# A change to a kernel

A Trainium2 kernel in raw Bass. Each change is traced through the code before it is run; then its result is given, and at the end why.

## The inputs

From the reference program:

~~~python
kernel_name = 'mk_xattn_ffn_d1_seqx_r4_f5fc03'
~~~

The reference program's inputs, by name, type and shape:

~~~text
x: float32 [8, 256, 512]
ctx_2048: float32 [8, 256, 512]
L0_xattn_Wi: float32 [1536, 16]
L0_xattn_bi: float32 [16]
L0_xattn_Wf: float32 [1536, 16]
L0_xattn_bf: float32 [16]
L0_xattn_ln_scale: float32 [512]
L0_ffn_gate_up_packed: int32 [2816, 64]
L0_ffn_gate_up_scales: float16 [4, 2816]
L0_ffn_down_packed: int32 [512, 176]
L0_ffn_down_scales: float16 [11, 512]
~~~

## The kernel

This version passes the check below. Parts that the changes do not touch are left out, as marked.

~~~python
from contextlib import ExitStack
import concourse.bass as bass
from concourse import mybir
F32 = mybir.dt.float32
F16 = mybir.dt.float16
I32 = mybir.dt.int32
ALU = mybir.AluOpType
ACT = mybir.ActivationFunctionType
AX = mybir.AxisListType
P = 128
B, S, E, NH = 8, 256, 512, 16
DH = E // NH
PAIRS = B // 2
TT = 2 * S // P
KT = E // P
HG = P // DH
I = 1408
FT = I // P
# ... lines 19 to 24 stand in the diff
EPS = 1e-6
FP4_SCALE = 16384.0
SIGN_MASK = 0x80008000 - (1 << 32)
MAGN_MASK = 0x0E000E00
VAR_MAX = 1e38
RSQRT_START = float(0x5F3759DF)
PARTS = ((0, 1), (2,), (3,))
GROWS = DH + NH
SPARE = 19
TURNS = (*range(KT, 2 * KT), *range(KT))
SCORES_AT = [1, 3, 5, 7, 9, 11, 13, 15]
EXPS = {h - 2: u for u, h in enumerate(SCORES_AT) if u}
# ... lines 37 to 42 stand in the diff
DN_PREP = {6: range(4), 7: range(4, 8), 8: range(8, FT)}
SPREAD = {SCORES_AT[1] + 3: 2, SCORES_AT[3] + 3: 3}
class Chain:
    def __init__(self, eng, sem):
        self.eng, self.sem, self.per, self.n, self.base = eng, sem, None, 0, 0
    def start(self, p):
        if self.per is None and self.n:
            self.per = self.n
        self.base = 0 if self.per is None else p * self.per
        self.n = 0
    def inc(self, ins):
        ins.then_inc(self.sem, 1)
        self.n += 1
    def wait(self):
        self.eng.wait_ge(self.sem, self.base + self.n)
    def link(self, ins):
        self.inc(ins)
        self.wait()
def xattn_ffn(nc, x, ctx, Wi, bi, Wf, bf, ln_scale, gu_packed, gu_scales, dn_packed, dn_scales, out):
# ... lines 62 to 64 left out
    negm_dram = nc.dram_tensor("negm_dram", (2 * NH, S), F32, kind="Internal").ap()
    es = ExitStack()
    with es:
        def sb(name, shape, dt=F32):
            return es.enter_context(nc.sbuf_tensor(name, shape, dt))
        def sem(name):
            return es.enter_context(nc.semaphore(name))
        ident = sb("ident", [P, P])
        ident16 = sb("ident16", [P, P], F16)
        neghalf = sb("neghalf", [P, TT])
        bias_col = sb("bias_col", [GROWS, 1])
        ln_row = sb("ln_row", [P, E])
        w_gate = sb("w_gate", [P, 3 * KT, GROWS])
        gu_val = sb("gu_val", [P, GU, KT, P], F16)
        w_down = sb("w_down", [P, FT, E])
        gu_scale = sb("gu_scale", [P, KT * GU])
        dn_scale = sb("dn_scale", [P, FT * KT])
        sc_raw = sb("sc_raw", [KT * GU, P], F16)
        dsc_raw = sb("dsc_raw", [FT * KT, P], F16)
        x_sb = sb("x_sb", [P, TT, E])
        x_res = sb("x_res", [P, TT, E])
        ctx_sb = sb("ctx_sb", [P, TT, E])
        tok = sb("tok", [P, TT, NH, DH + 1])
        xT = sb("xT", [P, 2 * KT, TT * P])
# ... lines 89 to 95 stand in the diff
        hT = sb("hT", [P, FT, TT * P])
        gates = negm[0:NH, 0].rearrange("q h s -> q (h s)").rearrange("q (g s) -> q g s", g=2)
        am = negm[0:NH, 1].rearrange("q h s -> q (h s)").rearrange("q (g s) -> q g s", g=2)
        lf = negm[0:NH, 2:4].rearrange("q u h s -> q (u h s)").rearrange("q (g s) -> q g s", g=4)
        nm = sb("nm", [NH, TT * P])
        aT = sb("aT", [P, 2, 2 * NH])
        floor = sb("floor", [P, 2, 2, NH])
        bst = sb("bst", [P, 2, TT, 6])
        mv = sb("mv", [P, 2, TT, 2])
        vv = sb("vv", [P, 2, TT])
        rs = sb("rs", [P, 2, TT])
        rk = sb("rk", [P, TT])
        vmean = sb("vmean", [P, 2, TT * NH])
        hn = sb("hn", [P, 4, TT * NH])
        hr = sb("hr", [P, TT * NH])
        ssq = sb("ssq", [P, TT])
        ms = sb("ms", [P, TT])
        yr = sb("yr", [P, TT])
# ... lines 114 to 128 left out
        yn = tok[:].rearrange("p a b c -> p a (b c)")[:, :, 0:E]
        osq = dmat[:].rearrange("p a b c d -> p (a b c d)")[:, 0:TT * E].rearrange(
            "p (g d) -> p g d", d=DH)
        pf = es.enter_context(nc.psum_tensor("pf", [P, 4, 512], F32))
        pq = es.enter_context(nc.psum_tensor("pq", [P, 3, 512], F32))
        po = es.enter_context(nc.psum_tensor("po", [P, 512], F32))
        pm = pq[:, 2]
# ... lines 136 to 139 left out
        def bank(q, h, g):
            if spare(q, h):
                return pq[:, g] if g < 3 else po[:]
# ... lines 143 to 145 left out
        def bank_y(p, n):
            if isinstance(p, int) and p == 0:
                return pq[:, n % 2]
            return pq[:, 2] if n % 2 == 0 else po[:]
# ... lines 150 to 158 left out
        const_ready = sem("const_ready")
# ... lines 160 to 178 left out
        v_ready = sem("v_ready")
# ... lines 180 to 183 left out
        gT_done = sem("gT_done")
        absf_ready = sem("absf_ready")
        softp_ready = sem("softp_ready")
        nm_ready = sem("nm_ready")
        am_ready = sem("am_ready")
        back_done = sem("back_done")
        aT_ready = sem("aT_ready")
# ... lines 191 to 196 stand in the diff
        pv_done = sem("pv_done")
        o_read = sem("o_read")
        osq_ready = sem("osq_ready")
        oscaled = sem("oscaled")
        hvar_ready = sem("hvar_ready")
        ols_ready = sem("ols_ready")
        x1_ready = sem("x1_ready")
# ... lines 204 to 210 left out
        t_ready = sem("t_ready")
        tsum_ready = sem("tsum_ready")
        acc_ready = sem("acc_ready")
# ... lines 214 to 218 left out
        ms_ready = sem("ms_ready")
        yr_ready = sem("yr_ready")
        o_ready = sem("o_ready")
        def take_wait(eng):
            eng.sem_inc(waits_taken, 1)
        block = es.enter_context(nc.Block())
        @block.sync
# ... lines 226 to 231 stand in the diff
                sp.dma_start(ctx_sb[:], ctx_pairs[p]).then_inc(s_ctx, 16)
            def load_xg(p, q):
                if q is not None:
                    sp.wait_ge(acc_ready, 4 * FT * q + 4 * FT)
                elif p > 0:
                    sp.wait_ge(dn32_ready, 4 * KT)
                sp.dma_start(xg, x_pairs[p]).then_inc(s_xg, 16)
            def load_x(p):
                sp.dma_start(x_sb[:], x_pairs[p]).then_inc(s_x, 16)
            def keep_residual(q):
                sp.wait_ge(yn_ready, q + 1)
                take_wait(sp)
                sp.wait_ge(x1_ready, 4 * q + 4)
                take_wait(sp)
                sp.dma_start(x_res[:], x_sb[:]).then_inc(s_res, 16)
                sp.wait_ge(s_res, 16 * q + 16)
                take_wait(sp)
            def spread_negm(p):
                sp.wait_ge(nm_ready, p + 1)
                take_wait(sp)
                sp.wait_ge(am_ready, 2 * p + 2)
                take_wait(sp)
                if not (isinstance(p, int) and p == 0):
                    sp.wait_ge(exp_done, UNITS * p)
                sp.dma_start(negm_dram.rearrange("(b h) s -> h b s", b=2),
                             nm[:].rearrange("h (b s) -> h b s", b=2)).then_inc(s_nm, 16)
                sp.wait_ge(s_nm, 16 * p + 16)
                take_wait(sp)
                load_units(range(1))
                sp.wait_ge(back_done, p + 1)
                take_wait(sp)
                load_units(range(1, 4))
            def late_negm(p):
                for u in range(4, UNITS):
                    sp.wait_ge(exp_done, UNITS * p + u - 3)
                    load_units((u,))
            def load_units(units):
                for u in units:
                    hg, b = u // 2, u % 2
                    r = b * NH + hg * HG
                    sp.dma_start(negm[:, u % 4].rearrange("q h s -> q (h s)"),
                                 negm_dram[r:r + HG, :].rearrange("h s -> (h s)").partition_broadcast(P)
                                 ).then_inc(s_negm[u % 4], 16)
            def store(q, tiles):
                for tt in tiles:
                    sp.wait_ge(o_ready, TT * (q + 1) + tt + 1)
                    sp.dma_start(out_pairs[q][:, tt], x_res[:, tt]).then_inc(s_out, 16)
                if tt == TT - 1:
                    sp.wait_ge(s_out, 16 * TT * q + 16 * TT)
                    take_wait(sp)
            def iteration(p, q, n):
                if q is not None:
# ... lines 284 to 293 stand in the diff
                if n is not None:
                    spread_negm(n)
                if q is not None:
                    store(q, range(2, TT))
            load_xg(0, None)
            load_ctx(0)
            for i, w in enumerate((Wi, Wf)):
                sp.dma_start(w_gate[:, :, i * DH:i * DH + NH], w.rearrange("(k q) h -> q k h", q=P)
                             ).then_inc(s_const, 16)
            for i, v in enumerate((bi, bf)):
                sp.dma_start(bias_col[i * DH:i * DH + NH], v.rearrange("(h o) -> h o", o=1)
# ... lines 305 to 318 left out
        def _(pool):
            def setup():
                pool.memset(ident[:], 0.0).then_inc(const_ready, 1)
                pool.wait_ge(const_ready, 1)
                pool.affine_select(out=ident[:], in_=ident[:], compare_op=ALU.not_equal, fill=1.0, base=0,
                                   pattern=[[-1, P]], channel_multiplier=1).then_inc(const_ready, 1)
                pool.wait_ge(const_ready, 2)
                pool.tensor_copy(ident16[:], ident[:]).then_inc(const_ready, 1)
                pool.memset(neghalf[:], -0.5).then_inc(const_ready, 1)
# ... lines 328 to 334 stand in the diff
            def centre_v(p):
                pool.wait_ge(vmean_ready, p + 1)
                pool.wait_ge(s_ctx, 16 * p + 16)
                if not (isinstance(p, int) and p == 0):
                    pool.wait_ge(pv_done, UNITS * p)
                for tt in range(TT):
                    m = vmean[:, 1, tt * NH:(tt + 1) * NH].unsqueeze(2).to_broadcast([P, NH, DH])
                    pool.tensor_tensor(v_sb[:, tt, :, 0:DH],
                                       ctx_sb[:, tt].rearrange("q (h d) -> q h d", d=DH), m, ALU.add
                                       ).then_inc(v_ready, 1)
# ... lines 345 to 355 stand in the diff
                for tt in range(TT):
                    pool.wait_ge(osq_ready, 2 * p + 1 + tt // 2)
                    o = tok[:, tt, :, 0:DH]
                    pool.tensor_tensor(o, o, ln_row[:].rearrange("q (h d) -> q h d", d=DH), ALU.mult
                                       ).then_inc(ols_ready, 1)
                pool.wait_ge(s_x, 16 * p + 16)
                for tt in range(TT):
                    pool.wait_ge(oscaled, TT * p + tt + 1)
                    xt = x_sb[:, tt].rearrange("q (h d) -> q h d", d=DH)
                    pool.tensor_tensor(xt, xt, tok[:, tt, :, 0:DH], ALU.add).then_inc(x1_ready, 1)
# ... lines 366 to 368 left out
            def sum_t(q, h):
                pool.wait_ge(t_ready, 4 * FT * q + 2 * h + 2)
                t = ffn[:, 2 * (h % 2)]
                pool.tensor_tensor(t, t, ffn[:, 2 * (h % 2) + 1], ALU.add).then_inc(tsum_ready, 1)
            def gated(q, j):
                pool.wait_ge(acc_ready, 4 * FT * q + 4 * j + 4)
                pool.wait_ge(gg_ready, FT * q + j + 1)
                pool.tensor_tensor(hT[:, j], ffn[:, 6 + j % 2], th[:, j % 2], ALU.mult
                                   ).then_inc(h_ready, 1)
            def down(q, part):
                pool.wait_ge(ms_ready, 3 * q + part + 1)
                c = slice(PARTS[part][0], PARTS[part][-1] + 1)
# ... lines 381 to 425 left out
        @block.scalar
        def _(act):
            chain = Chain(act, act_g)
            def read_xT(p, half):
                for m in range(half * KT, half * KT + KT):
                    n = TURNS[m]
# ... lines 432 to 438 stand in the diff
                act.wait_ge(absf_ready, p + 1)
                chain.link(act.activation(lf[:, 1], lf[:, 0], ACT.Exp, scale=-1.0))
                act.activation(lf[:, 2], lf[:, 1], ACT.Ln, bias=1.0).then_inc(softp_ready, 1)
            def floors(p):
                act.wait_ge(aT_ready, p + 1)
                if not (isinstance(p, int) and p == 0):
                    act.wait_ge(hvar_ready, p)
# ... lines 446 to 451 stand in the diff
                act.wait_ge(aT_ready, p + 1)
                if u >= 2:
                    act.wait_ge(pv_done, UNITS * p + u - 1)
                elif not (isinstance(p, int) and p == 0):
# ... lines 456 to 466 stand in the diff
                act.wait_ge(pv_done, UNITS * p + u + 1)
                act.activation(tok[:, 2 * b:2 * b + 2, hg * HG:(hg + 1) * HG, :].rearrange(
                                   "q c h d -> q c (h d)"),
# ... lines 470 to 476 stand in the diff
                               ).then_inc(osq_ready, 1)
            def read_yT(p):
                for n in range(KT):
                    act.wait_ge(yT_done, KT * p + n + 1)
                    if n == 0 and not (isinstance(p, int) and p == 0):
                        act.wait_ge(pu_done, 8 * FT * p)
                    act.activation(yT[:, 0, n], bank_y(p, n), ACT.Copy).then_inc(yh_ready, 1)
            def scale_t(q, h):
                o = h // 2 + h % 2 * FT
                if h >= 2:
                    act.wait_ge(acc_ready, 4 * FT * q + 2 * h - 3)
                for g in range(2):
                    act.wait_ge(pu_done, 8 * FT * q + 4 * h + g + 1)
                    act.activation(ffn[:, 2 * (h % 2) + g], bank(q, h, g), ACT.Copy,
                                   scale=gu_scale[:, g * GU + o:g * GU + o + 1]).then_inc(t_ready, 1)
            def tanh(q, j):
                act.wait_ge(acc_ready, 4 * FT * q + 4 * j + 2)
# ... lines 494 to 524 left out
            def iteration(p, q, n):
                for h in range(GU):
                    if q is not None:
                        scale_t(q, h)
                    elif h % 2 == 0 and h > 0:
# ... lines 530 to 573 left out
            iteration(None, PAIRS - 1, None)
        @block.tensor
        def _(pe):
            def turn_x(p, half):
                first = isinstance(p, int) and p <= 1
                for m in range(half * KT, half * KT + KT):
                    n = TURNS[m]
# ... lines 581 to 587 stand in the diff
                        pe.wait_ge(xn_ready, p + 1)
                    if m >= 2:
                        pe.wait_ge(xT_read, 2 * KT * p + m - 1)
                    for tt in range(TT):
                        c = slice((n % KT) * P, (n % KT + 1) * P)
                        src = xg[:, tt, c] if n < KT else ctx_sb[:, tt, c]
                        last = pe.transpose(pq[:, m % 2, tt * P:(tt + 1) * P], src, ident[:])
                    last.then_inc(xT_done, 1)
            def gate_sums(p):
# ... lines 597 to 599 left out
                elif not (isinstance(p, int) and p == 1):
                    pe.wait_ge(yh_ready, KT * p)
                    pe.wait_ge(yl_ready, KT * p)
                for k in range(2 * KT):
                    last = pe.matmul(pm[0:GROWS, :], w_gate[:, k], xT[:, k], start=(k == 0), stop=(k == 2 * KT - 1))
                last.then_inc(g_done, 1)
            def turn_back(p):
                pe.wait_ge(am_ready, 2 * p + 2)
                take_wait(pe)
                for w in range(2):
                    for c in range(2):
                        for b in range(2):
# ... lines 612 to 632 stand in the diff
                    pe.wait_ge(acc_ready, 4 * FT * q + 2)
                if u == 0:
                    pe.wait_ge(v_ready, TT * p + TT)
                if u > 0:
                    pe.wait_ge(o_read, UNITS * p + u)
# ... lines 638 to 657 stand in the diff
                    if n >= 2:
                        pe.wait_ge(yh_ready, KT * p + n - 1)
                        pe.wait_ge(yl_ready, KT * p + n - 1)
                    for tt in range(TT):
                        last = pe.transpose(bank_y(p, n)[:, tt * P:(tt + 1) * P],
                                            yn[:, tt, n * P:(n + 1) * P], ident[:])
                    last.then_inc(yT_done, 1)
            def ffn_up(q, h):
                if h == 0:
                    pe.wait_ge(yh_ready, KT * q + KT)
                    pe.wait_ge(yl_ready, KT * q + KT)
# ... lines 669 to 679 stand in the diff
                        pass
                    elif prev < 0 or spare(q, prev) != spare(q, h):
                        pe.wait_ge(o_ready, TT * q + g + 1)
                    elif g < 2:
                        pe.wait_ge(t_ready, 4 * FT * q + 2 * prev + 1 + g)
                    else:
                        pe.wait_ge(acc_ready, 4 * FT * q + 2 * prev - 1 + g)
                    for part in range(2):
                        last = pe.matmul(bank(q, h, g), gu_val[:, h // 2 + h % 2 * FT, g], yT[:, part, g],
                                         start=(part == 0), stop=(part == 1))
                    last.then_inc(pu_done, 1)
            def down(q, tt, js):
                if tt == 0 and js[0] == 0:
                    pe.wait_ge(t_ready, 4 * FT * (q + 1) - 2)
                if tt == 2 and js[0] == 0:
                    pe.wait_ge(acc_ready, 4 * FT * (q + 1) - 2)
                for j in js:
                    if tt == 0:
                        pe.wait_ge(h_ready, FT * q + j + 1)
                    last = pe.matmul(pf[:, tt], hT[:, j, tt * P:(tt + 1) * P], w_down[:, j],
                                     start=(j == 0), stop=(j == FT - 1))
                if js[-1] == FT - 1:
                    last.then_inc(dn_done, 1)
            def prepare(j):
                if j == 0:
                    pe.wait_ge(const_ready, 6)
# ... lines 706 to 709 left out
                for n in GU_PREP.get(j, ()):
# ... lines 711 to 715 left out
                    for o in range(2):
                        for g in range(KT):
                            k = (o * KT + g) * P
                            last = pe.transpose(
# ... lines 720 to 722 left out
                    last.then_inc(gut_done, 1)
                for n in DN_PREP.get(j, ()):
# ... lines 725 to 729 left out
                    for o in range(KT):
                        last = pe.transpose(
                            pf[:, n % 4, o * P:(o + 1) * P],
                            dn_f32[:, o, n * P:(n + 1) * P],
                            ident[:])
                    last.then_inc(dnt_done, 1)
            def iteration(p, q, n):
                for h in range(GU):
                    if q is not None:
                        ffn_up(q, h)
                    elif h % 2 == 0 and h > 0:
                        prepare(h // 2)
                    if p is not None:
                        if q is None and h in VALUES and VALUES[h] + 1 < UNITS:
# ... lines 744 to 751 stand in the diff
                    down(q, 2, range(5))
                if n is not None:
                    turn_x(n, 0)
                if p is not None and q is not None:
                    turn_y(p)
                if n is not None:
# ... lines 758 to 770 left out
            pe.wait_ge(const_ready, 6)
# ... lines 772 to 783 left out
        def _(dve):
            g1, g2, po_steps = Chain(dve, dve_g1), Chain(dve, dve_g2), Chain(dve, dve_p)
            def stats(chain, src, k, tt):
                chain.link(dve.bn_stats(bst[:, k, tt], src))
                take_wait(dve)
                chain.inc(dve.bn_aggr(mv[:, k, tt], bst[:, k, tt]))
            def norm1_sums(p):
# ... lines 791 to 794 left out
                g1.wait()
                dve.tensor_scalar(vv[:, 0], mv[:, 0, :, 1], EPS_LN, None, ALU.add).then_inc(var1_ready, 1)
            def norm1(p):
                dve.wait_ge(rstd1_ready, p + 1)
                for tt in range(TT):
                    last = dve.tensor_scalar(xg[:, tt], xg[:, tt], mv[:, 0, tt, 0:1], rs[:, 0, tt:tt + 1],
                                             ALU.subtract, ALU.mult)
                last.then_inc(xn_ready, 1)
            def v_means(p):
                dve.wait_ge(s_ctx, 16 * p + 16)
                g1.link(dve.tensor_reduce(vmean[:, 0], ctx_sb[:].rearrange("q t (h d) -> q (t h) d", d=DH),
                                       AX.X, ALU.add))
                dve.tensor_scalar(vmean[:, 1], vmean[:, 0], -1.0 / DH, None, ALU.mult).then_inc(vmean_ready, 1)
# ... lines 808 to 816 stand in the diff
            def gate_rows(p):
                g2.start(p)
                dve.wait_ge(g_done, p + 1)
                if isinstance(p, int) and p == 0:
                    dve.wait_ge(s_const, 16 * 7)
                f = slice(DH, DH + NH)
                g2.link(dve.tensor_scalar(gates[:, 1], pm[f, :], bias_col[f], None, ALU.add))
                dve.scalar_tensor_tensor(lf[:, 0], gates[:, 1], -1.0, gates[:, 1], ALU.mult, ALU.max
                                         ).then_inc(absf_ready, 1)
                g2.link(dve.tensor_scalar(gates[:, 0], pm[0:NH, :], bias_col[0:NH], None, ALU.add))
            def scans(p):
                dve.wait_ge(softp_ready, p + 1)
                g2.link(dve.scalar_tensor_tensor(lf[:, 3], gates[:, 1], 0.0, lf[:, 2], ALU.min, ALU.subtract))
                batches = slice(0, S), slice(S, 2 * S)
                for b in batches:
                    g2.inc(dve.tensor_tensor_scan(lf[:, 1, b], lf[:, 3, b], lf[:, 3, b], 0.0, ALU.add, ALU.min))
                g2.wait()
                ins = dve.tensor_tensor(am[:, 0], gates[:, 0], lf[:, 1], ALU.subtract)
                ins.then_inc(am_ready, 1)
                dve.wait_ge(am_ready, 2 * p + 1)
                for b in batches:
                    g2.inc(dve.tensor_tensor_scan(lf[:, 2, b], am[:, 0, b], am[:, 0, b], -3.0e38,
                                                  ALU.max, ALU.max))
                g2.wait()
# ... lines 841 to 846 stand in the diff
                dve.wait_ge(back_done, p + 1)
                dve.tensor_copy(aT[:].rearrange("q c n -> q (c n)"), pm[:, 0:4 * NH]).then_inc(aT_ready, 1)
            def products(p, u, blks):
# ... lines 850 to 864 stand in the diff
                                       ALU.max))
                link(dve.tensor_scalar(hn[:, 1], hn[:, 1], EPS, None, ALU.add))
                link(dve.tensor_tensor(hn[:, 2], hn[:, 1], hn[:, 1], ALU.mult))
                dve.wait_ge(osq_ready, 2 * p + 2)
                link(dve.tensor_reduce(hn[:, 0], osq, AX.X, ALU.add))
                link(dve.tensor_scalar(hn[:, 1], hn[:, 0], 1.0 / DH, None, ALU.mult))
                dve.scalar_tensor_tensor(hn[:, 3], hn[:, 2], EPS, hn[:, 1], ALU.mult, ALU.add
# ... lines 872 to 876 left out
                link(dve.tensor_scalar(hr[:].bitcast(I32), hn[:, 0].bitcast(I32), -1.0, RSQRT_START,
                                       ALU.mult, ALU.add))
                for _ in range(3):
                    link(dve.tensor_tensor(hn[:, 0], hr[:], hr[:], ALU.mult))
                    link(dve.scalar_tensor_tensor(hn[:, 1], hn[:, 0], -0.5, hn[:, 3], ALU.mult, ALU.mult))
                    link(dve.scalar_tensor_tensor(hr[:], hn[:, 1], 1.5, hr[:], ALU.add, ALU.mult))
                for tt in range(TT):
                    dve.wait_ge(ols_ready, TT * p + tt + 1)
                    o = tok[:, tt, :, 0:DH]
                    r = hr[:, tt * NH:(tt + 1) * NH].unsqueeze(2).to_broadcast([P, NH, DH])
                    dve.tensor_tensor(o, o, r, ALU.mult).then_inc(oscaled, 1)
            def norm2_sums(p):
# ... lines 889 to 891 left out
                po_steps.wait()
                dve.tensor_scalar(vv[:, 1], mv[:, 1, :, 1], EPS_LN, None, ALU.add).then_inc(var2_ready, 1)
            def norm2(p):
                dve.wait_ge(rstd2_ready, p + 1)
                po_steps.link(dve.tensor_scalar(rk[:], rs[:, 1], PX, None, ALU.mult))
                for tt in range(TT):
                    last = dve.tensor_scalar(yn[:, tt].rearrange("q (w i h) -> q w h i", i=4, h=2),
                                             x_sb[:, tt].rearrange("q (w h i) -> q w h i", i=4, h=2),
                                             mv[:, 1, tt, 0:1], rk[:, tt:tt + 1], ALU.subtract, ALU.mult)
                last.then_inc(yn_ready, 1)
            def low_yT(p):
                for n in range(KT):
                    dve.wait_ge(yh_ready, KT * p + n + 1)
                    dve.tensor_tensor(yT[:, 1, n], bank_y(p, n), yT[:, 0, n], ALU.subtract
                                      ).then_inc(yl_ready, 1)
            def ffn_up(q, h, p, u):
                j, w = h // 2, h % 2
                o = j + w * FT
                if u is not None:
                    products(p, u, (0,))
                acc = ffn[:, 4 + 2 * w + j % 2]
                if w == 1 and j >= 2:
                    dve.wait_ge(h_ready, FT * q + j - 1)
                dve.wait_ge(tsum_ready, 2 * FT * q + h + 1)
# ... lines 916 to 929 stand in the diff
                                         ALU.add, ALU.mult).then_inc(gg_ready, 1)
            def down(q, part):
                tiles = PARTS[part]
                c = slice(tiles[0], tiles[-1] + 1)
                dve.wait_ge(ss_ready, TT * q + tiles[-1] + 1)
                dve.tensor_scalar(ms[:, c], ssq[:, c], 1.0 / E, EPS, ALU.mult, ALU.add).then_inc(ms_ready, 1)
                dve.wait_ge(yr_ready, 3 * q + part + 1)
                dve.wait_ge(s_res, 16 * q + 16)
                for tt in tiles:
                    dve.scalar_tensor_tensor(x_res[:, tt], pf[:, tt], yr[:, tt:tt + 1], x_res[:, tt],
                                             ALU.mult, ALU.add).then_inc(o_ready, 1)
# ... lines 941 to 945 left out
            def decode(words, dst, a, bb, i):
# ... lines 947 to 950 left out
                                           ALU.bitwise_and))
                else:
                    step(dve.tensor_scalar(bb, words, 3, MAGN_MASK, ALU.logical_shift_right,
                                           ALU.bitwise_and))
                step(dve.tensor_tensor(dst(i), a, bb, ALU.bitwise_or))
                if i == 3:
# ... lines 957 to 963 stand in the diff
                dve.wait_ge(s_words, 32)
                o = slice(j * FT, (j + 1) * FT)
                a, bb = (bits[:, k * FT * NW:(k + 1) * FT * NW].rearrange("q (o w) -> q o w", o=FT)
                         for k in range(2))
                for i in range(4):
                    decode(gu_words[:, o], lambda i: gu_bits[:, o, :, i], a, bb, i)
            def prepare_down(j):
# ... lines 971 to 980 left out
                for i in range(4):
                    s = dn_scale[:].rearrange("q (g o) -> q g o", o=KT)[:, :, o]
                    dve.tensor_tensor(
                        dn_f32[:, o].rearrange("q (g w h i) -> q i g w h", g=FT, h=2, i=4)[:, i],
                        dn_fp4[:, o, i], s.unsqueeze(2).unsqueeze(3).to_broadcast([P, FT, 16, 2]),
                        ALU.mult).then_inc(dn32_ready, 1)
            def iteration(p, q, n):
# ... lines 988 to 1007 stand in the diff
                    gate_rows(n)
                    norm2(p)
                    scans(n)
                    low_yT(p)
# ... lines 1012 to 1017 stand in the diff
                if p is not None:
                    post(p)
                if n is not None:
                    norm1_sums(n)
                if p is not None:
                    norm2_sums(p)
# ... lines 1024 to 1028 left out
                if n is not None:
                    v_means(n)
# ... lines 1031 to 1045 left out
            v_means(0)
# ... lines 1047 to 1062 left out
def kernel(**inputs):
# ... lines 1064 to 1073 left out
    args.append(nc.dram_tensor("out_0", (B, S, E), F32, kind="ExternalOutput").ap())
# ... lines 1075 to 1077 left out
~~~

## The check

Each version is built for the chip and then run in the instruction-level simulator with its race detector on. The run must end, and the outputs must be finite and agree with the reference within bounds. A version can fail by a data race, a semaphore race, a deadlock, NaN or inf, wrong values, a read of memory that it has not written, or a refusal by the build. The simulator fills memory that was never written with NaN and refuses most reads of bytes that still belong to an earlier tile.

## Change 1, to the kernel above

~~~diff
--- before.py
+++ after.py
@@ -19,6 +19,7 @@
 GU = 2 * FT
 NW = E // 8
 DW = I // 8
+BLKS = 2
 UNITS = 2 * KT
 PX = 1024.0
 EPS_LN = 1e-5
@@ -37,6 +38,7 @@
 SCORES = {h: u for u, h in enumerate(SCORES_AT)}
 VALUES = {h + 1: u for u, h in enumerate(SCORES_AT)}
 READ_O = {h + 2: u for u, h in enumerate(SCORES_AT)}
+ADD = VALUES
 SQUARES = {16: 0, 18: 1}
 ALONE = 17
 GU_PREP = {0: range(5), 1: range(5, 7), 2: range(7, 9), 3: range(9, FT)}
@@ -89,7 +91,12 @@
         v_sb = sb("v_sb", [P, TT, NH, DH + 1])
         q_diag = sb("q_diag", [P, 2, HG, TT * P])
         negm = sb("negm", [P, 4, HG, S])
-        dmat = sb("dmat", [P, 2, 3, HG, P])
+        dmat = sb("dmat", [P, 2, BLKS, HG, P])
+        vw = sb("vw", [P, 2, HG, DH + 1])
+        state = sb("state", [P, 2, HG, DH + 1])
+        own_rows = sb("own_rows", [P, HG, DH + 1])
+        later = sb("later", [P, 2, HG, DH + 1])
+        decay = sb("decay", [P, 2, NH])
         yT = sb("yT", [P, 2, KT, TT * P], F16)
         ffn = sb("ffn", [P, 8, TT * P])
         th = sb("th", [P, 2, TT * P])
@@ -191,6 +198,11 @@
         floor_ready = sem("floor_ready")
         qdiag_ready = sem("qdiag_ready")
         qk_done = sem("qk_done")
+        vw_ready = sem("vw_ready")
+        st_done = sem("st_done")
+        state_ready = sem("state_ready")
+        later_ready = sem("later_ready")
+        o_whole = sem("o_whole")
         exp_done = sem("exp_done")
         mask_done = sem("mask_done")
         prod_done = sem("prod_done")
@@ -226,6 +238,8 @@
         def _(sp):
             def load_ctx(p):
                 if not (isinstance(p, int) and p == 0):
+                    sp.wait_ge(st_done, UNITS * p)
+                    take_wait(sp)
                     sp.wait_ge(xT_done, 2 * KT * p)
                     take_wait(sp)
                     sp.wait_ge(v_ready, TT * p)
@@ -284,10 +298,12 @@
                     keep_residual(q)
                 if p is not None:
                     load_x(p)
+                    late_negm(p)
+                    if q is None:
+                        load_xg(n, q)
                     if n is not None:
                         load_ctx(n)
-                    late_negm(p)
-                if n is not None:
+                if n is not None and q is not None:
                     load_xg(n, q)
                 if q is not None:
                     store(q, range(2))
@@ -328,7 +344,16 @@
                 pool.memset(v_sb[:, :, :, DH:DH + 1], 1.0).then_inc(const_ready, 1)
                 pool.memset(q_diag[:], 0.0).then_inc(const_ready, 1)
                 pool.memset(w_gate[:, :, NH:DH], 0.0).then_inc(const_ready, 1)
-                pool.wait_ge(const_ready, 7)
+                pool.memset(own_rows[:], float(DH) ** -0.5).then_inc(const_ready, 1)
+                pool.wait_ge(const_ready, 8)
+                pool.affine_select(out=own_rows[:], in_=own_rows[:], compare_op=ALU.is_ge, fill=0.0, base=0,
+                                   pattern=[[-DH, HG], [0, DH + 1]], channel_multiplier=1
+                                   ).then_inc(const_ready, 1)
+                pool.wait_ge(const_ready, 9)
+                pool.affine_select(out=own_rows[:], in_=own_rows[:], compare_op=ALU.is_ge, fill=0.0,
+                                   base=DH - 1, pattern=[[DH, HG], [0, DH + 1]], channel_multiplier=-1
+                                   ).then_inc(const_ready, 1)
+                pool.wait_ge(const_ready, 10)
             def rstd1(p):
                 pool.wait_ge(var1_ready, p + 1)
                 pool.tensor_tensor(rs[:, 0], vv[:, 0], neghalf[:, 0:TT], ALU.pow).then_inc(rstd1_ready, 1)
@@ -345,11 +370,18 @@
             def mask(p, u):
                 pool.wait_ge(exp_done, UNITS * p + u + 1)
                 take_wait(pool)
-                for blk in (0, 2):
+                for blk in range(BLKS):
                     d = dmat[:, u % 2, blk]
                     pool.affine_select(out=d, in_=d, compare_op=ALU.is_ge, fill=0.0, base=0,
                                        pattern=[[0, HG], [1, P]], channel_multiplier=-1
                                        ).then_inc(mask_done, 1)
+                hg, b = u // 2, u % 2
+                if u == 0:
+                    pool.wait_ge(v_ready, TT * p + TT)
+                pool.wait_ge(mask_done, 2 * UNITS * p + 2 * u + 1)
+                pool.tensor_tensor(vw[:, u % 2], v_sb[:, 2 * b, hg * HG:(hg + 1) * HG, :],
+                                   dmat[:, u % 2, 0, :, P - 1:P].to_broadcast([P, HG, DH + 1]), ALU.mult
+                                   ).then_inc(vw_ready, 1)
             def post(p):
                 if isinstance(p, int) and p == 0:
                     pool.wait_ge(s_const, 16 * 7)
@@ -432,7 +464,8 @@
                     act.wait_ge(xT_done, 2 * KT * p + m + 1)
                     if m == 0 and not (isinstance(p, int) and p == 0):
                         act.wait_ge(qdiag_ready, NH * p)
-                        act.wait_ge(qk_done, 3 * UNITS * p)
+                        act.wait_ge(qk_done, BLKS * UNITS * p)
+                        act.wait_ge(pv_done, UNITS * p)
                     act.activation(xT[:, n], pq[:, m % 2], ACT.Copy).then_inc(xT_read, 1)
             def softplus(p):
                 chain.start(p)
@@ -446,6 +479,8 @@
                 act.activation(floor[:].rearrange("q b c h -> q c b h"),
                                pm[:, 4 * NH:8 * NH].rearrange("q (c b h) -> q c b h", c=2, b=2),
                                ACT.Exp).then_inc(floor_ready, 1)
+                act.activation(decay[:].rearrange("q b h -> q (b h)"), pm[:, 8 * NH:10 * NH], ACT.Exp
+                               ).then_inc(floor_ready, 1)
             def exps(p, u):
                 hg, b = u // 2, u % 2
                 act.wait_ge(s_negm[u % 4], 32 * p + 16 * (u // 4) + 16)
@@ -456,11 +491,9 @@
                     act.wait_ge(hvar_ready, p)
                 for h in range(HG):
                     bh = b * NH + hg * HG + h
-                    act.activation(dmat[:, u % 2, 0:2, h],
-                                   negm[:, u % 4, h].rearrange("q (c s) -> q c s", c=2), ACT.Exp,
-                                   bias=aT[:, 0, bh:bh + 1])
-                    last = act.activation(dmat[:, u % 2, 2, h], negm[:, u % 4, h, P:S], ACT.Exp,
-                                          bias=aT[:, 1, bh:bh + 1])
+                    for c in range(BLKS):
+                        last = act.activation(dmat[:, u % 2, c, h], negm[:, u % 4, h, c * P:(c + 1) * P],
+                                              ACT.Exp, bias=aT[:, c, bh:bh + 1])
                 last.then_inc(exp_done, 1)
             def read_o(p, u):
                 hg, b = u // 2, u % 2
@@ -470,7 +503,7 @@
                                po[:, 0:2 * HG * (DH + 1)].rearrange("q (c n) -> q c n", c=2),
                                ACT.Copy).then_inc(o_read, 1)
             def squares(p, b):
-                act.wait_ge(o_read, UNITS * p + UNITS - 1 + b)
+                act.wait_ge(o_whole, UNITS * p + UNITS - 1 + b)
                 act.wait_ge(pv_done, UNITS * p + UNITS - 1 + b)
                 g = slice(b * 2 * NH, (b + 1) * 2 * NH)
                 act.activation(osq[:, g], tok[:].rearrange("q t h d -> q (t h) d")[:, g, 0:DH], ACT.Square
@@ -581,7 +614,8 @@
                     if m == 0:
                         pe.wait_ge(s_ctx, 16 * p + 16)
                         if not (isinstance(p, int) and p == 0):
-                            pe.wait_ge(prod_done, 3 * UNITS * p)
+                            pe.wait_ge(prod_done, BLKS * UNITS * p)
+                            pe.wait_ge(later_ready, UNITS * p)
                         if not first:
                             pe.wait_ge(t_ready, 4 * FT * (p - 1))
                     if m == KT:
@@ -612,21 +646,33 @@
                             k = (2 * (2 * w + c) + b) * NH
                             last = pe.transpose(pm[:, k:k + NH], am[:, w, b * S + c * P:b * S + (c + 1) * P],
                                                 ident[0:NH, 0:NH])
+                for b in range(2):
+                    last = pe.transpose(pm[:, (8 + b) * NH:(9 + b) * NH], lf[:, 0, b * S + P:(b + 1) * S],
+                                        ident[0:NH, 0:NH])
                 last.then_inc(back_done, 1)
             def scores(p, q, u):
                 hg, b = u // 2, u % 2
                 pe.wait_ge(qdiag_ready, NH * p + HG * (hg + 1))
                 if u == 0:
-                    pe.wait_ge(floor_ready, p + 1)
-                for blk, (t, s) in enumerate(((0, 0), (0, 1), (1, 1))):
+                    pe.wait_ge(floor_ready, 2 * p + 2)
+                for blk in range(BLKS):
                     if u > 0:
-                        pe.wait_ge(prod_done, 3 * UNITS * p + 3 * u - 2 + blk)
+                        pe.wait_ge(prod_done, BLKS * UNITS * p + BLKS * (u - 1) + blk + 1)
                     elif q is not None:
-                        pe.wait_ge(*((t_ready, 4 * FT * q + 1), (t_ready, 4 * FT * q + 2),
-                                     (acc_ready, 4 * FT * q + 1))[blk])
-                    k0, q0 = b * S + t * P, b * S + s * P
-                    pe.matmul(pq[:, blk], xT[:, KT + hg, k0:k0 + P],
-                              q_diag[:, hg % 2, :, q0:q0 + P], start=True, stop=True).then_inc(qk_done, 1)
+                        pe.wait_ge(*((t_ready, 4 * FT * q + 1), (acc_ready, 4 * FT * q + 1))[blk])
+                    t0 = b * S + blk * P
+                    pe.matmul(pq[:, 2 * blk], xT[:, KT + hg, t0:t0 + P],
+                              q_diag[:, hg % 2, :, t0:t0 + P], start=True, stop=True).then_inc(qk_done, 1)
+            def state_sums(p, q, u):
+                hg, b = u // 2, u % 2
+                pe.wait_ge(vw_ready, UNITS * p + u + 1)
+                if u > 0:
+                    pe.wait_ge(later_ready, UNITS * p + u)
+                elif q is not None:
+                    pe.wait_ge(t_ready, 4 * FT * q + 2)
+                pe.matmul(pq[:, 1, 0:HG * (DH + 1)], ctx_sb[:, 2 * b, hg * P:(hg + 1) * P],
+                          vw[:, u % 2].rearrange("q h d -> q (h d)"), start=True, stop=True
+                          ).then_inc(st_done, 1)
             def values(p, q, u):
                 hg, b = u // 2, u % 2
                 if u == 0 and q is not None:
@@ -638,20 +684,21 @@
                 elif not (isinstance(p, int) and p == 0):
                     pe.wait_ge(o_read, UNITS * p)
                 for s in range(2):
-                    pe.wait_ge(prod_done, 3 * UNITS * p + 3 * u + 1 + 2 * s)
+                    pe.wait_ge(prod_done, BLKS * UNITS * p + BLKS * u + 1 + s)
                     for h in range(HG):
-                        o = po[:, (s * HG + h) * (DH + 1):(s * HG + h + 1) * (DH + 1)]
-                        head = hg * HG + h
-                        for t in range(s + 1):
-                            last = pe.matmul(o, dmat[:, u % 2, s + t, h], v_sb[:, 2 * b + t, head],
-                                             start=(t == 0), stop=(t == s))
-                last.then_inc(pv_done, 1)
+                        pe.matmul(po[:, (s * HG + h) * (DH + 1):(s * HG + h + 1) * (DH + 1)],
+                                  dmat[:, u % 2, s, h], v_sb[:, 2 * b + s, hg * HG + h],
+                                  start=True, stop=True)
+                pe.wait_ge(state_ready, UNITS * p + u + 1)
+                pe.matmul(pq[:, 1, HG * (DH + 1):2 * HG * (DH + 1)], xT[:, hg, b * S + P:(b + 1) * S],
+                          state[:, u % 2].rearrange("q h d -> q (h d)"), start=True, stop=True
+                          ).then_inc(pv_done, 1)
             def turn_y(p):
                 pe.wait_ge(yn_ready, p + 1)
                 if isinstance(p, int) and p == 0:
                     pe.wait_ge(xT_read, 2 * KT * 2)
                 else:
-                    pe.wait_ge(prod_done, 3 * UNITS * (p + 1))
+                    pe.wait_ge(prod_done, BLKS * UNITS * (p + 1))
                     pe.wait_ge(o_read, UNITS * (p + 1))
                     pe.wait_ge(acc_ready, 4 * FT * p)
                 for n in range(KT):
@@ -669,11 +716,12 @@
                 prev = h - 1 if h and spare(q, h - 1) == spare(q, h) else h - 2
                 if spare(q, h) and h == 0:
                     pe.wait_ge(xT_read, 2 * KT * (q + 2))
-                    pe.wait_ge(floor_ready, q + 2)
+                    pe.wait_ge(floor_ready, 2 * (q + 2))
                     pe.wait_ge(o_read, UNITS * (q + 1))
                 elif spare(q, h) and (prev < 0 or not spare(q, prev)):
                     pairs = PAIRS if isinstance(q, int) and q == PAIRS - 1 else q + 2
-                    pe.wait_ge(prod_done, 3 * UNITS * pairs)
+                    pe.wait_ge(prod_done, BLKS * UNITS * pairs)
+                    pe.wait_ge(later_ready, UNITS * pairs)
                     pe.wait_ge(o_read, UNITS * pairs)
                 for g in range(KT):
                     if spare(q, h) and (prev < 0 or not spare(q, prev)):
@@ -744,8 +792,11 @@
                             scores(p, q, VALUES[h] + 1)
                         if h in VALUES:
                             values(p, q, VALUES[h])
+                            if q is None and VALUES[h] + 1 < UNITS:
+                                state_sums(p, q, VALUES[h] + 1)
                         if h in SCORES and (q is not None or SCORES[h] == 0):
                             scores(p, q, SCORES[h])
+                            state_sums(p, q, SCORES[h])
                 if q is not None:
                     down(q, 0, range(FT))
                     down(q, 1, range(FT))
@@ -808,9 +859,9 @@
             def spread_q(p, hg):
                 dve.wait_ge(xT_read, 2 * KT * p + KT + hg + 1)
                 if isinstance(p, int) and p == 0 and hg == 0:
-                    dve.wait_ge(const_ready, 7)
+                    dve.wait_ge(const_ready, 10)
                 if hg >= 2:
-                    dve.wait_ge(qk_done, 3 * UNITS * p + 6 * (hg - 1))
+                    dve.wait_ge(qk_done, BLKS * (UNITS * p + 2 * (hg - 1)))
                 for h in range(HG):
                     r = slice(h * DH, (h + 1) * DH)
                     dve.tensor_copy(q_diag[r, hg % 2, h], xT[r, hg]).then_inc(qdiag_ready, 1)
@@ -841,6 +892,12 @@
                 if not (isinstance(p, int) and p == 0):
                     dve.wait_ge(s_nm, 16 * p)
                 dve.tensor_scalar(nm[:], lf[:, 2], -1.0, None, ALU.mult).then_inc(nm_ready, 1)
+                dve.wait_ge(nm_ready, p + 1)
+                for b in range(2):
+                    c = slice(b * S + P, (b + 1) * S)
+                    g2.inc(dve.tensor_scalar(lf[:, 0, c], nm[:, c], nm[:, b * S + P - 1:b * S + P], None,
+                                             ALU.subtract))
+                g2.wait()
                 dve.scalar_tensor_tensor(am[:, 1], lf[:, 2], -1.0, lf[:, 1], ALU.mult, ALU.subtract
                                          ).then_inc(am_ready, 1)
             def read_a(p):
@@ -850,15 +907,35 @@
                 for blk in blks:
                     if blk == 0:
                         dve.wait_ge(mask_done, 2 * UNITS * p + 2 * u + 2)
-                    dve.wait_ge(qk_done, 3 * UNITS * p + 3 * u + blk + 1)
+                        dve.wait_ge(vw_ready, UNITS * p + u + 1)
+                    dve.wait_ge(qk_done, BLKS * UNITS * p + BLKS * u + blk + 1)
                     d = dmat[:, u % 2, blk].rearrange("q h s -> q (h s)")
-                    dve.scalar_tensor_tensor(d, pq[:, blk], float(DH) ** -0.5, d, ALU.mult, ALU.mult
+                    dve.scalar_tensor_tensor(d, pq[:, 2 * blk], float(DH) ** -0.5, d, ALU.mult, ALU.mult
                                              ).then_inc(prod_done, 1)
+            def keep_state(p, u):
+                dve.wait_ge(st_done, UNITS * p + u + 1)
+                dve.tensor_tensor(state[:, u % 2], pq[:, 1, 0:HG * (DH + 1)].rearrange(
+                    "q (h d) -> q h d", h=HG), own_rows[:], ALU.mult).then_inc(state_ready, 1)
+            def later_part(p, u):
+                hg, b = u // 2, u % 2
+                dve.wait_ge(pv_done, UNITS * p + u + 1)
+                if u == 0:
+                    dve.wait_ge(floor_ready, 2 * p + 2)
+                dve.tensor_tensor(later[:, u % 2], pq[:, 1, HG * (DH + 1):2 * HG * (DH + 1)].rearrange(
+                                      "q (h d) -> q h d", h=HG),
+                                  decay[:, b, hg * HG:(hg + 1) * HG].unsqueeze(2).to_broadcast(
+                                      [P, HG, DH + 1]), ALU.mult).then_inc(later_ready, 1)
+            def add_later(p, u):
+                hg, b = u // 2, u % 2
+                dve.wait_ge(o_read, UNITS * p + u + 1)
+                dve.wait_ge(later_ready, UNITS * p + u + 1)
+                o = tok[:, 2 * b + 1, hg * HG:(hg + 1) * HG, :]
+                dve.tensor_tensor(o, o, later[:, u % 2], ALU.add).then_inc(o_whole, 1)
             def post(p):
                 link = po_steps.link
                 po_steps.start(p)
                 sums = tok[:].rearrange("q t h d -> q (t h) d")
-                dve.wait_ge(o_read, UNITS * p + UNITS)
+                dve.wait_ge(o_whole, UNITS * p + UNITS)
                 link(dve.scalar_tensor_tensor(hn[:, 0], sums[:, :, DH], -1.0, sums[:, :, DH],
                                               ALU.mult, ALU.max))
                 link(dve.tensor_tensor(hn[:, 1], hn[:, 0], floor[:].rearrange("q b c h -> q (b c h)"),
@@ -916,14 +993,13 @@
                 dve.wait_ge(pu_done, 8 * FT * q + 4 * h + 3)
                 dve.scalar_tensor_tensor(acc, bank(q, h, 2), gu_scale[:, 2 * GU + o:2 * GU + o + 1],
                                          ffn[:, 2 * w], ALU.mult, ALU.add).then_inc(acc_ready, 1)
-                if u is not None:
-                    products(p, u, (1,))
                 dve.wait_ge(pu_done, 8 * FT * q + 4 * h + 4)
                 dve.wait_ge(acc_ready, 4 * FT * q + 2 * h + 1)
                 dve.scalar_tensor_tensor(acc, bank(q, h, 3), gu_scale[:, 3 * GU + o:3 * GU + o + 1],
                                          acc, ALU.mult, ALU.add).then_inc(acc_ready, 1)
                 if u is not None:
-                    products(p, u, (2,))
+                    products(p, u, (1,))
+                    keep_state(p, u)
             def gate(q, j):
                 dve.wait_ge(th_ready, FT * q + j + 1)
                 dve.scalar_tensor_tensor(th[:, j % 2], th[:, j % 2], 1.0, ffn[:, 4 + j % 2],
@@ -957,7 +1033,7 @@
                     dve.sem_inc(fp4_ready, 1)
             def gate_weights():
                 dve.wait_ge(s_const, 16 * 7)
-                dve.wait_ge(const_ready, 7)
+                dve.wait_ge(const_ready, 10)
                 dve.tensor_tensor(w_gate[:, KT:2 * KT], w_gate[:, KT:2 * KT], w_gate[:, 2 * KT:3 * KT],
                                   ALU.add).then_inc(wg_ready, 1)
             def prepare_up(j):
@@ -988,20 +1064,24 @@
                 for h in range(GU):
                     u = SCORES.get(h) if p is not None else None
                     if u is not None and q is None:
-                        products(p, u, range(3))
+                        products(p, u, range(BLKS))
+                        keep_state(p, u)
                     if q is not None:
                         if h % 2 == 0 and h > 0:
                             gate(q, h // 2 - 1)
                         ffn_up(q, h, p, u)
                     elif 3 <= h < 11:
                         prepare_down(h - 3)
+                    if p is not None and h in VALUES:
+                        later_part(p, VALUES[h])
+                    if p is not None and h in ADD:
+                        add_later(p, ADD[h])
                     if p is not None and h in SPREAD:
                         spread_q(p, SPREAD[h])
                     if q is None and h == 12:
                         norm1_sums(n)
                     if q is None and h == 14:
                         norm1(n)
-                        v_means(n)
                 if q is None:
                     post(p)
                     norm2_sums(p)
@@ -1012,6 +1092,7 @@
                     read_a(n)
                     spread_q(n, 0)
                     spread_q(n, 1)
+                    v_means(n)
                     return
                 if q is not None:
                     gate(q, FT - 1)
~~~

### Trace

1. The diff by hunk.
 - BLKS = 2, ADD = VALUES: constants.
 - SBUF: dmat shrinks to [P,2,2,HG,P]; vw, state, own_rows, later, decay are new.
 - Semaphores: vw_ready, st_done, state_ready, later_ready, o_whole.
 - sync: load_ctx also waits on st_done; late_negm, load_xg and load_ctx are reordered.
 - gpsimd: own_rows is built, const_ready reaches 10; mask covers both blocks and makes vw.
 - scalar: read_xT waits, decay in floors, exps per block, squares on o_whole.
 - tensor: turn_x waits, two more transposes from lf[:,0], scores into banks pq[0] and pq[2], state_sums and a state matmul into pq[1], waits scaled by BLKS.
 - vector: scans writes lf[:,0]; products, keep_state, later_part, add_later; post on o_whole; v_means moved to the end of the q-None iteration.

2. Shapes. HG = 128/32 = 4, DH+1 = 33, HG*33 = 132 columns. pq[1] holds state in 0:132 and the later part in 132:264, inside 512 fp32. The new pm transposes reach 10*16 = 160 columns. osq views dmat[:,0:TT*E] = 4*512 = 2048 elements; new dmat holds 2*2*4*128 = 2048, so the view is full but legal. SBUF: dmat loses 1024 floats = 4096 B; vw, state, later add 3*264*4 = 3168 B, own_rows 528 B, decay 128 B: 3824 B. Net growth is negative.

3. Mathematics. The q block 0 by t block 0 and the diagonal (1,1) remain; the block (k in 0, q in 1) becomes state-based. D = exp(a_t + negm_s) with t in block 0 and s in block 1. vw multiplies v by dmat[:,u%2,0,:,127], that is exp(a_t - m_127), since column 127 survives the mask for all partitions. The decay is exp(negm_s - negm_127): lf[:,0,c] = nm[c] - nm[127], transposed and exponentiated. The product matches. nm = -lf2, so nm_s - nm_127 <= 0 if lf2 is a running max: no overflow there.

4. Orientation of state. The matmul is lhsT = ctx_sb[:,2b,hg*P:...] (tokens × dims), rhs = vw (tokens × 132), giving [dims, h*33+d]. ctx is k untransposed, as xT[:,KT+hg] is its transpose. own_rows keeps rows with p - 32h >= 0 and 31 + 32h - p >= 0, scaled by DH^-0.5. lhsT = xT[:,hg, b*S+P:(b+1)*S] (dims × queries); q comes from the same xT[r,hg] that feeds q_diag. Columns b*S+P.. are tile 2b+1, matching tok[:,2b+1]. Correct.

5. Is the dmat broadcast legal? dmat[:,u%2,0,:,P-1:P] is [P,4,1], broadcast to [P,4,33]. In affine_select of own_rows the pattern has two free dims, matching [P,4,33]. gpsimd touches SBUF only.

6. mask and vw. mask_done counts 2 per unit, unchanged total. vw waits mask_done >= 16p+2u+1 with both increments from Pool; block 0's is first. Can the second arrive first? Pool is in order per core; the fetch at 2u+1 needs blk 0. Could the increments come out of order? The Trainium skill gives Pool a strict FIFO, each core working its own partitions; vw works per partition. The previous code already counted such increments on one queue. Closed. v_ready >= 4p+4 is waited for at u == 0 and centre_v runs on the same engine. vw[u%2] overwritten at u+2: the reader is state_sums(u). Mask(u+2) waits exp_done(u+3 count), exps(u+2) waits pv_done u+1, i.e. values(u) complete; on PE values(u) follows state_sums(u) in order and waits state_ready(u), which follows st_done(u). Ordered. In the next pair, u=0: vw slot 0 was read by u=6, and exps at u<2 waits on something in lines left unshown plus hvar_ready; post follows o_whole. Closed.

7. products in place on dmat block 0 waits vw_ready >= 8p+u+1, so vw has read column 127 before the overwrite. Good.

8. PE order with q a number, at h in SCORES: values(u-1) came at h = VALUES, that is h-1 for u>0. Order: scores(0), state_sums(0) at h=1; values(0) at h=2; scores(1) at h=3. state_sums(u>0) waits later_ready >= 8p+u: later_part(u-1) done. DVE at h=1: ffn_up with products(0),(1), keep_state(0); at h=2: ffn_up(2), later_part(0), add_later(0). DVE ffn_up(2) needs pu_done of PE ffn_up(2), issued before values(0). Values(0) waits state_ready(0) from h=1. later_part waits pv_done(0). add_later waits o_read(0): ACT read_o is at h+2 = READ_O = 3. What does ACT do at h=3 before read_o(0)? scale_t(q,3) waits acc_ready >= 44q+3 (2*3-3) and pu_done for h=3. acc_ready 3 comes from DVE ffn_up(1). pu_done for h=3, g 0 and 1: PE ffn_up(3) waits. DVE is stuck in add_later(0) at h=2 until read_o. PE at h=3, g: prev = 2 if same spare kind, or h-2 = 1.

9. Does that close a cycle? PE ffn_up(3) needs, for g<2, t_ready of prev, and for g>=2 acc_ready >= 2*prev-1+g. With prev = 1 (alternate bank sets not used while h<19 not spare) prev = h-1 = 2 when spare(2)==spare(3): then g=2: 2*2-1+2 = 5, g=3: 6. acc_ready after DVE ffn_up(2) is 6, issued before later_part(0). So PE ffn_up(3) is satisfied; g=0,1 need t_ready 5,6 from scale_t(2), fine. ACT scale_t(3) needs pu_done 13, 14 and acc_ready 3: met. Any other ACT work before read_o at h=3, perhaps exps and tanh, would be in lines 530 onward left out. If tanh(q,j) at h=3 precedes read_o: tanh(0) needs acc_ready 4j+2... = 2 or, in the text, line `acc_ready, 4*FT*q+4*j+2`, i.e. DVE ffn_up(0): met. exps(u): EXPS = {h-2: u}: u=1 at h=1, u=2 at h=3. exps(2) waits pv_done >= 8p+1, met by values(0). Then s_negm[2]. Met: late_negm concerns u>=4 and exp_done u-3.

10. Last unit: VALUES[16]=7, READ_O[17]=7; add_later(7) at h=16; scale_t(17) needs acc_ready 31 of 34 available. SQUARES {16:0, 18:1}: squares(0) waits o_whole >= 8p+7 at ACT h=16, which needs add_later(6) at DVE h=14 and read_o(6) at h=15. Met. squares(1) at 18 waits o_whole 8, after read_o(7). b=0's tok tiles 0,1: u even; needs add_later(6), seven increments in order. But osq overwrites dmat: osq g for b=0 covers 2*NH*DH = 1024 columns, exactly dmat slot 0. Slot 0's last user is values(6) with pv_done >= 7: waited. b=1 covers slot 1, pv_done 8. Previously slot size was 1536; now aligned. Also vw reads of slot 0 finished earlier. Good.

11. Bank conflicts on pq[1]. PE writes 132:264 at values(u) after state_ready(u), so the DVE read is over. state_sums(u+1) waits later_ready. In the q-None iteration: scores(1) then values(0), then state_sums(1), DVE: at h=1 products(0), keep_state(0); h=2 later_part(0), add_later(0); read_o on ACT at h=3. PE values(0) at h=2 needs only state_ready. state_sums(1) needs later_ready 1. ACT at h=3 in q-None has no scale_t. Met. ffn scores use pq[2] against pm: floors read pm before floor_ready 2p+2. Does pq[2] collide with ACT's decay? scores waits both floor increments. scores u==0, q a number: bank 2 waits acc_ready 44q+1, i.e. ffn_up(0) g=2 read. But bank for spare... pq[:,g] spare when h=0 evidently. state_sums(0) on pq[1] waits t_ready 2. Closed.

12. lf[:,0] was read by ACT's first Exp, before softp_ready. The scalar operand nm[:,...] is waited via nm_ready. lf[:,0] sits in negm[0:16,2]; loads of negm slot 2 wait back_done, which follows the transposes. PE waits am_ready 2p+2, whose increment follows g2.wait(). lf occupies negm slots 2,3; gates and am slots 0,1: load_units(range(1)) writes slot 0 (gates and am? gates is negm[0:NH,0], am slot 1) after am_ready 2; gates done. Fine.

13. decay: floors waits aT_ready and hvar_ready(p); decay of the previous pair is read by later_part, before post on DVE in order; hvar_ready follows. Pm read by ACT and aT copy by DVE: floors waits aT_ready. Finite.

14. load_ctx now waits st_done >= 8p after late_negm: in iteration with p, n, ctx n overwrites after pair p's state_sums. With q None, load_xg(n) precedes load_ctx, so norm1_sums(n) at h=12 on DVE is not held. v_means moved to after spread_q(n,1). But turn_x(n,0) uses TURNS starting with ctx; needs s_ctx only. gate: centre_v waits vmean_ready; needed at state_sums. xg load waits dn32_ready 16, DVE h 3..10 prepare_down: done by h=10. In that wait sync holds; late_negm is already issued. No cycle. v_means uses g1.link in the moved place: Chain counts by g1.n, and norm1_sums starts it in lines left out; per = n for the iteration is the same total as v_means still follows norm1_sums. g1.wait inside norm1_sums unaffected.

15. spread_q(hg>=2) at SCORES_AT[1]+3 = 6: waits qk_done 2*(8p+2): unit 1's scores. But q_diag slot 0 was read by units 0,1: count 4. Correct. read_xT's pv_done >= 8p covers the new xT read. own_rows: const_ready waits 10 on DVE; the earlier PE waits of 6 keep their order. Same-engine later → add_later waits later_ready. later slot reuse: later_part(u+2) waits pv_done, which values(u+2) raises after waiting state_ready of keep_state(u+2), issued on DVE after add_later(u).

16. The riskiest access is the shared bank pq[1], closed by `pe.wait_ge(later_ready, UNITS * p + u)` and the state_ready wait. turn_y for p=0 uses pq[n%2], waiting xT_read 16 and yn_ready, which follows post and o_whole, hence later_ready. For other p, bank_y uses pq[2] and po, waited by prod_done and o_read. The forecast is that the version passes, with remaining doubt about unprinted lines and semaphore ordering.

Verdict before the run: it passes the check (chance of passing: 70 in 100).

### Result

The version passed the check.

## Why change 1 passed

A near version failed with a data race:

~~~text
RaceCondition: Single-core race (core 0)
WRITE(dmat) without proper synchronization with prior op READ(dmat) which is Pool instruction #23, but this WRITE is only synchronized with Pool instructions through #22.
Prior Instruction I-317 :  PL TensorTensor wait:S[mask_done]>=1 out=[dt.float32@vw_set:[[264, 128], [1, 132]]] in=[dt.float32@v_sb_set:[[2112, 128], [1, 132]], dt.float32@dmat_set+127:[[2048, 128], [128, 4], [0, 33]]] op=AluOpType.mult  update:S[vw_ready]++1
[cut]
~~~

From that version to this one:

~~~diff
--- before.py
+++ after.py
@@ -664,4 +664,6 @@
                     pe.matmul(pq[:, 2 * blk], xT[:, KT + hg, t0:t0 + P],
                               q_diag[:, hg % 2, :, t0:t0 + P], start=True, stop=True).then_inc(qk_done, 1)
+            def state_sums(p, q, u):
+                hg, b = u // 2, u % 2
                 pe.wait_ge(vw_ready, UNITS * p + u + 1)
                 if u > 0:
@@ -791,6 +793,9 @@
                         if h in VALUES:
                             values(p, q, VALUES[h])
+                            if q is None and VALUES[h] + 1 < UNITS:
+                                state_sums(p, q, VALUES[h] + 1)
                         if h in SCORES and (q is not None or SCORES[h] == 0):
                             scores(p, q, SCORES[h])
+                            state_sums(p, q, SCORES[h])
                 if q is not None:
                     down(q, 0, range(FT))
@@ -903,4 +908,5 @@
                     if blk == 0:
                         dve.wait_ge(mask_done, 2 * UNITS * p + 2 * u + 2)
+                        dve.wait_ge(vw_ready, UNITS * p + u + 1)
                     dve.wait_ge(qk_done, BLKS * UNITS * p + BLKS * u + blk + 1)
                     d = dmat[:, u % 2, blk].rearrange("q h s -> q (h s)")
~~~

The riskiest spot is `dmat[:, u % 2, 0]`. Pool's new `tensor_tensor` reads column 127 of it (`P - 1:P`) to form `vw`, and the vector engine's `products` then multiplies the same block in place.

The `mask_done` wait for `2 * u + 2` covers only the two `affine_select` increments. The multiply follows them on Pool and signals `vw_ready` alone. The line that orders the overwrite behind it is `dve.wait_ge(vw_ready, UNITS * p + u + 1)`, under `if blk == 0`.

The near version lacked that line. Its message names I-317 as the unordered reader, with input `dmat_set+127`, stride 128, count 4, and says the write was synchronized only through Pool #22 while the read is #23. The writer is not named; likely it is `products` on block 0, and #22 the second `affine_select`. There the `vw_ready` wait stood on the tensor queue behind the matmuls that raise `qk_done`, so `products` could start without it.

The deciding rule, from the message and the code: a wait on a semaphore that an engine's compute instructions increment orders those instructions and the compute that precedes them on that engine, not what the engine issues after them. Block 1 needs no such wait, since `vw` reads block 0 only.

On a chip. No chip run of this version is shown, and a pass in the simulator leaves that open.

The trace in hindsight. Step 7 decided it: it names the `vw_ready` wait before the overwrite.
- Step 6: "something in lines left unshown" is false. For `u < 2` the printed branch waits on `hvar_ready` alone.
- Step 9: "With prev = 1" is false under its own condition; `prev` is 2.
- Step 11: "needs only state_ready" is false. `values` also waits on `v_ready` at `u == 0` and on `prod_done`.
- Step 14: "needs s_ctx only" is false. `turn_x` at `m == 0` also waits on `prod_done` and `later_ready`.

Steps 9 and 11 rest on the left-out definition of `spare`, and step 14 on left-out parts of `norm1_sums` and `prepare_down`. The pass settles the doubts about deadlock and bank order for the simulator.

To carry over. When a change adds a reader of a buffer that another engine later overwrites in place, check that the overwriter's wait follows from this reader's completion, as a wait on the semaphore this reader itself increments does, and not only from earlier instructions on the reader's queue.
